# A change to a kernel

A Trainium2 kernel in raw Bass. Each change is traced through the code before it is run; then its result is given, and at the end why.

## The inputs

From the reference program:

~~~python
kernel_name = 'mk_cond_resid_d2_seqx_r8_54fb96'
~~~

The reference program's inputs, by name, type and shape:

~~~text
x: float32 [8, 256, 128]
cond_8: float32 [8, 8]
L0_cond_W_up: float32 [8, 256, 128]
L0_cond_b_up: float32 [8, 256]
L0_cond_W_gate: float32 [8, 256, 128]
L0_cond_b_gate: float32 [8, 256]
L0_cond_W_down: float32 [8, 128, 256]
L0_cond_b_down: float32 [8, 128]
L1_cond_skill_gate: float32 [8, 128, 512]
L1_cond_skill_up: float32 [8, 128, 512]
L1_cond_skill_down: float32 [8, 512, 128]
L1_cond_shared_gate: float32 [128, 512]
L1_cond_shared_up: float32 [128, 512]
L1_cond_shared_down: float32 [512, 128]
~~~

## The kernel

This version passes the check below.

~~~python
from contextlib import ExitStack
import concourse.bass as bass
from concourse import mybir
F32 = mybir.dt.float32
F32R = mybir.dt.float32r
U32 = mybir.dt.uint32
ALU = mybir.AluOpType
ACT = mybir.ActivationFunctionType
AXX = mybir.AxisListType.X
B, S, D = 8, 256, 128
E, TOP_K = 8, 2
H0, H1 = 256, 512
P = 128
C0, C1 = H0 // P, H1 // P
SCALE = 1.0 / 12
UP0, GATE0, DOWN0 = 0, H0, 2 * H0
BUP0 = DOWN0 + C0 * D
BGATE0 = BUP0 + C0
BDOWN0 = BGATE0 + C0
W0 = BUP0
R0 = BDOWN0 + 1
GATE1, UP1, DOWN1 = 0, H1, 2 * H1
W1 = DOWN1 + C1 * D
W0_PIECES = ((0, DOWN0), (DOWN0, W0))
W1_PIECES = ((0, DOWN1), (DOWN1, W1))
MLPS = TOP_K + 1
HALF = 2
STEPS = MLPS * C1 // HALF
H_RING = 3
PS_RING = 2
LAG = 2
AHEAD = 2
assert STEPS % H_RING == 0 and STEPS % PS_RING == 0
UP_AT, TANH_AT, SIGMOID_AT, SILU_AT, PRODUCT_AT, ROUND_AT, REST_AT, DOWN_AT = 1, 2, 2, 3, 4, 5, 5, 5
RESIDUAL_AT, X_HI_AT, X_LO_AT = 0, 1, 2
BIAS_AT = 1
ROUNDS_AT = {0: ("w0", 0), 1: (0, 0), 2: ("w0", 1), 3: (1, 0), 4: (0, 1), 5: (1, 1)}
WARM_UP = 28
def program(nc, x_t, cond, w0_packed, w1_packed, shared_packed, out_t):
    ctx = ExitStack()
    with ctx:
        def sb(name, shape, dt=F32):
            return ctx.enter_context(nc.sbuf_tensor(name, shape, dt))
        def ps(name):
            return ctx.enter_context(nc.psum_tensor(name, [P, 512], F32))
        def sem(name):
            return ctx.enter_context(nc.semaphore(name))
        cond_sb = sb("cond_sb", [P, B, E])
        top_v = sb("top_v", [P, B, E])
        top_i = sb("top_i", [P, B * E], U32)
        top_d = sb("top_d", [P, B, E])
        top_e = sb("top_e", [P, B, E])
        row_a = sb("row_a", [P, B])
        row_b = sb("row_b", [P, B])
        rw = sb("rw", [P, B, TOP_K])
        rw_n = sb("rw_n", [P, B, TOP_K])
        rw_t = sb("rw_t", [P, B, TOP_K])
        mix = sb("mix", [P, B * TOP_K])
        x = sb("x", [P, B * S])
        x_hi = sb("x_hi", [P, B * S], F32R)
        x_lo = sb("x_lo", [P, B * S], F32R)
        x1 = sb("x1", [P, B * S])
        x1_hi = sb("x1_hi", [P, B * S], F32R)
        x1_lo = sb("x1_lo", [P, B * S], F32R)
        w0_raw = [sb(f"w0_raw{j}", [P, R0]) for j in range(2)]
        w0_hi = [sb(f"w0_hi{j}", [P, W0], F32R) for j in range(2)]
        w0_lo = [sb(f"w0_lo{j}", [P, W0], F32R) for j in range(2)]
        bias0 = [sb(f"bias0_{j}", [P, R0 - BUP0]) for j in range(2)]
        half_bup0 = [sb(f"half_bup0_{j}", [P, C0]) for j in range(2)]
        w1_raw = [sb(f"w1_raw{k}", [P, W1]) for k in range(MLPS)]
        w1_hi = [sb(f"w1_hi{k}", [P, W1], F32R) for k in range(MLPS)]
        w1_lo = [sb(f"w1_lo{k}", [P, W1], F32R) for k in range(MLPS)]
        tanh0 = sb("tanh0", [P, C0 * S])
        sigmoid0 = sb("sigmoid0", [P, C0 * S])
        silu0 = [sb(f"silu0_{j}", [P, C0 * S]) for j in range(2)]
        h0 = [sb(f"h0_{j}", [P, C0 * S]) for j in range(2)]
        h0_hi = sb("h0_hi", [P, C0 * S], F32R)
        h0_lo = sb("h0_lo", [P, C0 * S], F32R)
        gelu_h = [sb(f"gelu_h1_{r}", [P, HALF * S]) for r in range(H_RING)]
        h = [sb(f"h1_{r}", [P, HALF * S]) for r in range(H_RING)]
        h_hi = [sb(f"h1_hi{r}", [P, HALF * S], F32R) for r in range(H_RING)]
        h_lo = [sb(f"h1_lo{r}", [P, HALF * S], F32R) for r in range(H_RING)]
        zeros_w = sb("zeros_w", [P, P], F32R)
        zeros_m = sb("zeros_m", [P, 512], F32R)
        table_in = sb("table_in", [P, 1])
        table_out = sb("table_out", [P, 2])
        gate1_ps = [ps(f"gate1_ps{r}") for r in range(PS_RING)]
        up1_ps = [ps(f"up1_ps{r}") for r in range(PS_RING)]
        out1_ps = ps("out1_ps")
        up0_ps, gate0_ps, out0_ps = ps("up0_ps"), ps("gate0_ps"), ps("out0_ps")
        def slot0(b):
            return int(isinstance(b, int) and b == 1)
        def loads0(b):
            return 1 if isinstance(b, int) and b < 2 else b
        def banks0(b):
            return (gate1_ps[1], up1_ps[1]) if slot0(b) else (up0_ps, gate0_ps)
        x_loaded = [sem(f"x_loaded{n}") for n in range(2)]
        w0_loaded = [sem(f"w0_loaded{j}") for j in range(2)]
        w1_loaded = [sem(f"w1_loaded{k}") for k in range(MLPS)]
        routed = sem("routed")
        route_step = sem("route_step")
        top_d_done = sem("top_d_done")
        top_e_done = sem("top_e_done")
        zeroed = sem("zeroed")
        x_hi_done = sem("x_hi_done")
        x_lo_first = sem("x_lo_first")
        x_lo_done = sem("x_lo_done")
        w0_hi_done = sem("w0_hi_done")
        w0_lo_first = sem("w0_lo_first")
        w0_lo_done = sem("w0_lo_done")
        bias0_ready = sem("bias0_ready")
        up0_ready = sem("up0_ready")
        gate0_ready = sem("gate0_ready")
        silu0_first = sem("silu0_first")
        tanh0_done = sem("tanh0_done")
        silu0_step = sem("silu0_step")
        h0_done = sem("h0_done")
        h0_hi_done = sem("h0_hi_done")
        h0_lo_done = sem("h0_lo_done")
        out0_ready = sem("out0_ready")
        x1_done = sem("x1_done")
        x1_hi_done = sem("x1_hi_done")
        x1_lo_done = sem("x1_lo_done")
        w1_hi_done = sem("w1_hi_done")
        w1_split = [[sem(f"w1_{what}_split{k}") for what in ("gate_up", "down")] for k in range(MLPS)]
        gate1_ready = sem("gate1_ready")
        up1_ready = sem("up1_ready")
        gelu_done = sem("gelu_done")
        h_done = sem("h_done")
        h_hi_done = sem("h_hi_done")
        h_lo_done = sem("h_lo_done")
        down_done = sem("down_done")
        y_done = sem("y_done")
        stored = sem("stored")
        cond_loaded = sem("cond_loaded")
        def row(t, b):
            return t[:, bass.ds(b * S, S)]
        def chunk(t, c):
            return t[:, c * S:(c + 1) * S]
        block = ctx.enter_context(nc.Block())
        @block.sync
        def _(sp):
            sp.dma_start(cond_sb[:, :, :].rearrange("p b e -> p (b e)"),
                         cond.partition_broadcast(P)).then_inc(cond_loaded, 16)
            def load0(b):
                sp.wait_ge(routed, b + 1)
                if b >= AHEAD:
                    if b == AHEAD:
                        sp.wait_ge(w0_lo_first, AHEAD + 1)
                        sp.wait_ge(bias0_ready, 2)
                    else:
                        sp.wait_ge(w0_lo_done, 2 * (b - AHEAD))
                        sp.wait_ge(bias0_ready, 2 * b)
                expert = sp.value_load(top_i[0:1, b * E:b * E + 1], min_val=0, max_val=E - 1)
                sp.dma_start(w0_raw[slot0(b)][:, :],
                             w0_packed[bass.ds(expert, 1), :, :].rearrange("e p n -> (e p) n")
                             ).then_inc(w0_loaded[slot0(b)], 16)
            def load1(b, k):
                sp.wait_ge(routed, b + 1)
                if b:
                    sp.wait_ge(w1_split[k][1], b)
                expert = sp.value_load(top_i[0:1, b * E + k:b * E + k + 1], min_val=0, max_val=E - 1)
                sp.dma_start(w1_raw[k][:, :],
                             w1_packed[bass.ds(expert, 1), :, :].rearrange("e p n -> (e p) n")
                             ).then_inc(w1_loaded[k], 16)
            def store(b):
                sp.wait_ge(y_done, b + 1)
                sp.dma_start(out_t[:, b * S:(b + 1) * S], row(x, b)).then_inc(stored, 16)
            for b in range(AHEAD):
                load0(b)
            for k in range(TOP_K):
                load1(0, k)
            sp.dma_start(x[:, AHEAD * S:B * S], x_t[:, AHEAD * S:B * S]).then_inc(x_loaded[1], 16)
            load0(AHEAD)
            sp.dma_start(w1_raw[TOP_K][:, :], shared_packed).then_inc(w1_loaded[TOP_K], 16)
            load1(1, 0)
            for b in range(B):
                if b + 1 < B:
                    load1(b + 1, 1)
                if b:
                    store(b - 1)
                if b + AHEAD + 1 < B:
                    load0(b + AHEAD + 1)
                if b + 2 < B:
                    load1(b + 2, 0)
            store(B - 1)
            sp.wait_ge(stored, 16 * B)
        @block.gpsimd
        def _(pool):
            def rest_w0(n, pieces):
                lo, hi = W0_PIECES[n]
                pool.wait_ge(w0_hi_done, pieces)
                nc.gpsimd.tensor_tensor(w0_lo[0][:, lo:hi], w0_raw[0][:, lo:hi], w0_hi[0][:, lo:hi].bitcast(F32),
                                        ALU.subtract).then_inc(w0_lo_done, 1)
            def rest_w1(k, n, pieces):
                lo, hi = W1_PIECES[n]
                pool.wait_ge(w1_hi_done, pieces)
                nc.gpsimd.tensor_tensor(w1_lo[k][:, lo:hi], w1_raw[k][:, lo:hi], w1_hi[k][:, lo:hi].bitcast(F32),
                                        ALU.subtract).then_inc(w1_split[k][n], 1)
            def rest_x(b):
                pool.wait_ge(x_hi_done, b - AHEAD + 2)
                nc.gpsimd.tensor_tensor(row(x_lo, b), row(x, b), row(x_hi, b).bitcast(F32),
                                        ALU.subtract).then_inc(x_lo_done, 1)
            def layer1(b, first=0, with0=True, with1=True):
                pieces1 = (b * TOP_K + MLPS) * 2
                for s in range(first, STEPS):
                    k, n = ROUNDS_AT[s]
                    if k == "w0" and with0:
                        rest_w0(n, (b + AHEAD) * 2 + n + 1)
                    elif k != "w0" and with1:
                        rest_w1(k, n, pieces1 + TOP_K * n + k + 1)
                    if first and 0 < s < B - AHEAD:
                        rest_x(AHEAD + s)
            for k in range(TOP_K):
                for n in range(2):
                    rest_w1(k, n, 2 * k + n + 1)
            rest_w1(TOP_K, 0, 2 * TOP_K + 1)
            rest_w0(0, AHEAD * 2 + 1)
            rest_x(AHEAD)
            rest_w1(TOP_K, 1, 2 * TOP_K + 2)
            layer1(0, first=1)
            with pool.Fori(1, B - AHEAD) as b:
                layer1(b)
            for b in range(B - AHEAD, B - 1):
                layer1(b, with0=False)
        @block.scalar
        def _(act):
            act.dma_start(x[:, 0:AHEAD * S], x_t[:, 0:AHEAD * S]).then_inc(x_loaded[0], 16)
            act.wait_ge(x_loaded[0], 16)
            nc.scalar.copy(x_hi[:, 0:AHEAD * S], x[:, 0:AHEAD * S]).then_inc(x_hi_done, 1)
            act.wait_ge(top_d_done, 1)
            nc.scalar.activation(top_e[:, :, :], top_d[:, :, :], ACT.Exp).then_inc(top_e_done, 1)
            act.wait_ge(zeroed, 1)
            nc.scalar.activation(table_out[:, 0:1], table_in[:, :], ACT.Silu)
            def round_x(b):
                if b == AHEAD:
                    act.wait_ge(x_loaded[1], 16)
                nc.scalar.copy(row(x_hi, b), row(x, b)).then_inc(x_hi_done, 1)
            def round_w0(b, n):
                j, (lo, hi) = slot0(b), W0_PIECES[n]
                if n == 0:
                    act.wait_ge(w0_loaded[j], loads0(b) * 16)
                if not isinstance(b, int) or b >= AHEAD:
                    act.wait_ge((gate0_ready, out0_ready)[n], b)
                nc.scalar.copy(w0_hi[j][:, lo:hi], w0_raw[j][:, lo:hi]).then_inc(w0_hi_done, 1)
            def round_w1(b, k, n, first=False):
                lo, hi = W1_PIECES[n]
                if n == 0:
                    act.wait_ge(w1_loaded[k], b * 16 + 16)
                if not first:
                    act.wait_ge((up1_ready, down_done)[n], (b - 1) * STEPS + 2 * (k + 1))
                nc.scalar.copy(w1_hi[k][:, lo:hi], w1_raw[k][:, lo:hi]).then_inc(w1_hi_done, 1)
            def silu(b):
                j, (up_ps, _) = slot0(b), banks0(b)
                act.wait_ge(bias0_ready, (b + 1) * 2)
                act.wait_ge(up0_ready, b + 1)
                for c in range(C0):
                    nc.scalar.activation(chunk(silu0[j], c), chunk(up_ps, c), ACT.Silu,
                                         bias=bias0[j][:, c:c + 1]).then_inc(silu0_first, 1)
            def half_tanh(b):
                j, (up_ps, _) = slot0(b), banks0(b)
                act.wait_ge(bias0_ready, (b + 1) * 2)
                act.wait_ge(up0_ready, b + 1)
                for c in range(C0):
                    ins = nc.scalar.activation(chunk(tanh0, c), chunk(up_ps, c), ACT.Tanh,
                                               bias=half_bup0[j][:, c:c + 1], scale=0.5)
                ins.then_inc(tanh0_done, 1)
            def round_h0(b):
                act.wait_ge(h0_done, (b + 1) * C0)
                act.wait_ge(out0_ready, b)
                nc.scalar.copy(h0_hi[:, :], h0[0][:, :]).then_inc(h0_hi_done, C0)
            def round_h0_first(b):
                if b:
                    act.wait_ge(out0_ready, b)
                for c in range(C0):
                    act.wait_ge(h0_done, b * C0 + c + 1)
                    nc.scalar.copy(chunk(h0_hi, c), chunk(h0[slot0(b)], c)).then_inc(h0_hi_done, 1)
            def gelu(n, s):
                act.wait_ge(gate1_ready, n + 1)
                nc.scalar.activation(gelu_h[s % H_RING][:, :], gate1_ps[s % PS_RING][:, :],
                                     ACT.Gelu_apprx_tanh).then_inc(gelu_done, 1)
            def round_h(n, s):
                act.wait_ge(h_done, n + 1)
                nc.scalar.copy(h_hi[s % H_RING][:, :], h[s % H_RING][:, :]).then_inc(h_hi_done, 1)
            def layer1(b, first=0, with0=True, last=False):
                for s in range(STEPS):
                    if s + 1 < STEPS or not last:
                        gelu(b * STEPS + s + 1, (s + 1) % STEPS)
                    round_h(b * STEPS + s, s)
                    if s == ROUND_AT and with0:
                        round_h0(b + AHEAD)
                    k, n = ROUNDS_AT[s]
                    if s < first:
                        pass
                    elif k == "w0" and with0:
                        round_w0(b + AHEAD, n)
                    elif k != "w0" and not last:
                        round_w1(b + 1, k, n)
                    if s == TANH_AT and with0:
                        half_tanh(b + AHEAD)
                    if first and 0 < s < B - AHEAD:
                        round_x(AHEAD + s)
            for n in range(2):
                for b in range(AHEAD):
                    round_w0(b, n)
            silu(0)
            round_h0_first(0)
            round_w1(0, 0, 0, first=True)
            silu(1)
            round_w1(0, 0, 1, first=True)
            round_h0_first(1)
            round_w1(0, 1, 0, first=True)
            nc.scalar.activation(table_out[:, 1:2], table_in[:, :], ACT.Gelu_apprx_tanh)
            round_w1(0, 1, 1, first=True)
            gelu(0, 0)
            round_w1(0, TOP_K, 0, first=True)
            round_w0(AHEAD, 0)
            round_x(AHEAD)
            round_w1(0, TOP_K, 1, first=True)
            layer1(0, first=1)
            with act.Fori(1, B - AHEAD) as b:
                layer1(b)
            for b in range(B - AHEAD, B):
                layer1(b, with0=False, last=b == B - 1)
        @block.vector
        def _(dve):
            nc.vector.memset(table_in[:, :], 0.0)
            nc.vector.memset(zeros_w[:, :].bitcast(F32), 0.0)
            nc.vector.memset(zeros_m[:, :].bitcast(F32), 0.0).then_inc(zeroed, 1)
            dve.wait_ge(cond_loaded, 16)
            steps = [0]
            def step(ins):
                ins.then_inc(route_step, 1)
                steps[0] += 1
                dve.wait_ge(route_step, steps[0])
            for b in range(B):
                step(nc.vector.max(top_v[:, b, :], cond_sb[:, b, :]))
                nc.vector.max_index(top_i[:, b * E:(b + 1) * E], top_v[:, b, :], cond_sb[:, b, :]).then_inc(routed, 1)
            nc.vector.tensor_tensor(top_d[:, :, :], top_v[:, :, :], top_v[:, :, 0:1].to_broadcast([P, B, E]),
                                    ALU.subtract).then_inc(top_d_done, 1)
            dve.wait_ge(x_hi_done, 1)
            nc.vector.tensor_tensor(x_lo[:, 0:AHEAD * S], x[:, 0:AHEAD * S], x_hi[:, 0:AHEAD * S].bitcast(F32),
                                    ALU.subtract).then_inc(x_lo_first, 1)
            def weigh():
                dve.wait_ge(top_e_done, 1)
                step(nc.vector.reduce_sum(row_a[:, :], top_e[:, :, :], AXX))
                step(nc.vector.reciprocal(row_b[:, :], row_a[:, :]))
                step(nc.vector.tensor_tensor(rw[:, :, :], top_e[:, :, 0:TOP_K],
                                             row_b[:, :].unsqueeze(2).to_broadcast([P, B, TOP_K]), ALU.mult))
                step(nc.vector.reduce_sum(row_a[:, :], rw[:, :, :], AXX))
                step(nc.vector.reciprocal(row_b[:, :], row_a[:, :]))
                step(nc.vector.tensor_tensor(rw_n[:, :, :], rw[:, :, :],
                                             row_b[:, :].unsqueeze(2).to_broadcast([P, B, TOP_K]), ALU.mult))
                step(nc.vector.tensor_scalar(rw_t[:, :, :], rw_n[:, :, :], 1.0 - SCALE, None, ALU.mult))
                step(nc.vector.scalar_tensor_tensor(mix[:, :].rearrange("p (b k) -> p b k", k=TOP_K), rw_n[:, :, :],
                                                    SCALE, rw_t[:, :, :], ALU.mult, ALU.add))
            def rest_w0(b, n):
                lo, hi = W0_PIECES[n]
                dve.wait_ge(w0_hi_done, AHEAD * n + b + 1)
                nc.vector.tensor_tensor(w0_lo[b][:, lo:hi], w0_raw[b][:, lo:hi],
                                        w0_hi[b][:, lo:hi].bitcast(F32), ALU.subtract).then_inc(w0_lo_first, 1)
            def copy_bias(b):
                j = slot0(b)
                dve.wait_ge(w0_loaded[j], loads0(b) * 16)
                nc.vector.tensor_copy(bias0[j][:, :], w0_raw[j][:, BUP0:R0]).then_inc(bias0_ready, 1)
                nc.vector.tensor_scalar(half_bup0[j][:, :], w0_raw[j][:, BUP0:BUP0 + C0], 0.5, None,
                                        ALU.mult).then_inc(bias0_ready, 1)
            def sigmoid(b):
                dve.wait_ge(tanh0_done, b - AHEAD + 1)
                nc.vector.tensor_scalar(sigmoid0[:, :], tanh0[:, :], 0.5, 0.5, ALU.mult, ALU.add
                                        ).then_inc(silu0_step, 1)
            def silu(b):
                j, (up_ps, _) = slot0(b), banks0(b)
                dve.wait_ge(silu0_step, (b - AHEAD) * 2 + 1)
                for c in range(C0):
                    ins = nc.vector.scalar_tensor_tensor(chunk(silu0[0], c), chunk(up_ps, c), bias0[j][:, c:c + 1],
                                                         chunk(sigmoid0, c), ALU.add, ALU.mult)
                ins.then_inc(silu0_step, 1)
            def product0(b):
                j, (_, gate_ps) = slot0(b), banks0(b)
                dve.wait_ge(gate0_ready, b + 1)
                for c in range(C0):
                    if isinstance(b, int) and b < AHEAD:
                        dve.wait_ge(silu0_first, b * C0 + c + 1)
                    elif c == 0:
                        dve.wait_ge(silu0_step, (b - AHEAD) * 2 + 2)
                    nc.vector.scalar_tensor_tensor(chunk(h0[slot0(b)], c), chunk(gate_ps, c),
                                                   bias0[j][:, C0 + c:C0 + c + 1],
                                                   chunk(silu0[j], c), ALU.add, ALU.mult).then_inc(h0_done, 1)
            def rest_h0(b):
                dve.wait_ge(h0_hi_done, (b + 1) * C0)
                nc.vector.tensor_tensor(h0_lo[:, :], h0[0][:, :], h0_hi[:, :].bitcast(F32),
                                        ALU.subtract).then_inc(h0_lo_done, C0)
            def rest_h0_first(b):
                for c in range(C0):
                    dve.wait_ge(h0_hi_done, b * C0 + c + 1)
                    nc.vector.tensor_tensor(chunk(h0_lo, c), chunk(h0[slot0(b)], c), chunk(h0_hi, c).bitcast(F32),
                                            ALU.subtract).then_inc(h0_lo_done, 1)
            def residual0(b):
                dve.wait_ge(out0_ready, b + 1)
                nc.vector.scalar_tensor_tensor(row(x1, b), out0_ps[:, 0:S], bias0[slot0(b)][:, 2 * C0:2 * C0 + 1],
                                               row(x, b), ALU.add, ALU.add).then_inc(x1_done, 1)
            def round_x1(b):
                dve.wait_ge(x1_done, b + 1)
                nc.vector.tensor_copy(row(x1_hi, b), row(x1, b)).then_inc(x1_hi_done, 1)
            def rest_x1(b):
                dve.wait_ge(x1_hi_done, b + 1)
                nc.vector.tensor_tensor(row(x1_lo, b), row(x1, b), row(x1_hi, b).bitcast(F32),
                                        ALU.subtract).then_inc(x1_lo_done, 1)
            def product(n, b, s):
                r, k = s % H_RING, s * HALF // C1
                dve.wait_ge(up1_ready, n + 1)
                dve.wait_ge(gelu_done, n + 1)
                if k < TOP_K:
                    ins = nc.vector.scalar_tensor_tensor(h[r][:, :], gelu_h[r][:, :],
                                                         mix[:, bass.ds(b * TOP_K + k, 1)],
                                                         up1_ps[s % PS_RING][:, :], ALU.mult, ALU.mult)
                else:
                    ins = nc.vector.tensor_tensor(h[r][:, :], gelu_h[r][:, :], up1_ps[s % PS_RING][:, :], ALU.mult)
                ins.then_inc(h_done, 1)
            def rest_h(n, r):
                dve.wait_ge(h_hi_done, n + 1)
                nc.vector.tensor_tensor(h_lo[r][:, :], h[r][:, :], h_hi[r][:, :].bitcast(F32),
                                        ALU.subtract).then_inc(h_lo_done, 1)
            def residual1(b):
                dve.wait_ge(down_done, (b + 1) * STEPS)
                nc.vector.tensor_tensor(row(x, b), out1_ps[:, 0:S], row(x1, b), ALU.add).then_inc(y_done, 1)
            def layer1(b, first=False, residual=True, with0=True, last=False):
                for s in range(STEPS):
                    if s < STEPS - 1:
                        product(b * STEPS + s + 1, b, s + 1)
                    elif not last:
                        product((b + 1) * STEPS, b + 1, 0)
                    rest_h(b * STEPS + s, s % H_RING)
                    if s == 0 and not first:
                        residual1(b - 1)
                    if residual:
                        if s == RESIDUAL_AT:
                            residual0(b + 1)
                        if s == X_HI_AT:
                            round_x1(b + 1)
                        if s == X_LO_AT:
                            rest_x1(b + 1)
                    if with0:
                        if s == BIAS_AT:
                            copy_bias(b + AHEAD)
                        if s == SIGMOID_AT:
                            sigmoid(b + AHEAD)
                        if s == SILU_AT:
                            silu(b + AHEAD)
                        if s == PRODUCT_AT:
                            product0(b + AHEAD)
                        if s == REST_AT:
                            rest_h0(b + AHEAD)
            rest_w0(0, 0)
            copy_bias(0)
            rest_w0(1, 0)
            copy_bias(1)
            for b in range(AHEAD):
                rest_w0(b, 1)
            product0(0)
            rest_h0_first(0)
            product0(1)
            residual0(0)
            round_x1(0)
            rest_x1(0)
            rest_h0_first(1)
            weigh()
            product(0, 0, 0)
            layer1(0, first=True)
            with dve.Fori(1, B - AHEAD) as b:
                layer1(b)
            layer1(B - 2, with0=False)
            layer1(B - 1, residual=False, with0=False, last=True)
            residual1(B - 1)
        @block.tensor
        def _(pe):
            def product3(out, w_hi, w_lo, m_hi, m_lo, start, stop):
                nc.tensor.matmul(out, w_hi, m_hi, start=start, stop=False)
                nc.tensor.matmul(out, w_hi, m_lo, start=False, stop=False)
                return nc.tensor.matmul(out, w_lo, m_hi, start=False, stop=stop)
            def wait_w0(b, n):
                if isinstance(b, int) and b < AHEAD:
                    pe.wait_ge(w0_lo_first, AHEAD * n + b + 1)
                else:
                    pe.wait_ge(w0_lo_done, (b - AHEAD) * 2 + n + 1)
            def up0_first():
                pe.wait_ge(x_lo_first, 1)
                pe.wait_ge(w0_hi_done, 1)
                m_hi, m_lo = row(x_hi, 0), row(x_lo, 0)
                for bank, at in zip(banks0(0), (UP0, GATE0)):
                    w_hi = w0_hi[0][:, at:at + P]
                    nc.tensor.matmul(chunk(bank, 0), w_hi, m_hi, start=True, stop=False)
                    nc.tensor.matmul(chunk(bank, 0), w_hi, m_lo, start=False, stop=False)
                wait_w0(0, 0)
                for bank, at, ready in zip(banks0(0), (UP0, GATE0), (up0_ready, gate0_ready)):
                    nc.tensor.matmul(chunk(bank, 0), w0_lo[0][:, at:at + P], m_hi, start=False, stop=True)
                    for c in range(1, C0):
                        cols = slice(at + c * P, at + (c + 1) * P)
                        last = product3(chunk(bank, c), w0_hi[0][:, cols], w0_lo[0][:, cols], m_hi, m_lo, True, True)
                    last.then_inc(ready, 1)
            def up0(b):
                j = slot0(b)
                wait_w0(b, 0)
                for bank, at, ready in zip(banks0(b), (UP0, GATE0), (up0_ready, gate0_ready)):
                    for c in range(C0):
                        cols = slice(at + c * P, at + (c + 1) * P)
                        last = product3(chunk(bank, c), w0_hi[j][:, cols], w0_lo[j][:, cols],
                                        row(x_hi, b), row(x_lo, b), True, True)
                    last.then_inc(ready, 1)
            def down0(b):
                j = slot0(b)
                wait_w0(b, 1)
                for c in range(C0):
                    if isinstance(b, int) and b < AHEAD:
                        pe.wait_ge(h0_lo_done, b * C0 + c + 1)
                    elif c == 0:
                        pe.wait_ge(h0_lo_done, (b + 1) * C0)
                    cols = slice(DOWN0 + c * D, DOWN0 + (c + 1) * D)
                    last = product3(out0_ps[:, 0:S], w0_hi[j][:, cols], w0_lo[j][:, cols],
                                    chunk(h0_hi, c), chunk(h0_lo, c), c == 0, c == C0 - 1)
                last.then_inc(out0_ready, 1)
            def up1(n, b, s, first=False):
                k, half = s * HALF // C1, s % (C1 // HALF)
                if s == 0:
                    pe.wait_ge(x1_lo_done, b + 1)
                if half == 0:
                    pe.wait_ge(w1_split[k][0], b + 1 if k < TOP_K else 1)
                if not first:
                    pe.wait_ge(gelu_done, n - PS_RING + 1)
                    pe.wait_ge(h_done, n - PS_RING + 1)
                for bank, at, ready in ((gate1_ps[s % PS_RING], GATE1, gate1_ready),
                                        (up1_ps[s % PS_RING], UP1, up1_ready)):
                    for c in range(HALF):
                        lo = at + (half * HALF + c) * P
                        last = product3(chunk(bank, c), w1_hi[k][:, lo:lo + P], w1_lo[k][:, lo:lo + P],
                                        row(x1_hi, b), row(x1_lo, b), True, True)
                    last.then_inc(ready, 1)
            def down1(n, b, s, first=False):
                r, k, half = s % H_RING, s * HALF // C1, s % (C1 // HALF)
                if s == 0 and not first:
                    pe.wait_ge(y_done, b)
                if half == 0:
                    pe.wait_ge(w1_split[k][1], b + 1 if k < TOP_K else 1)
                pe.wait_ge(h_lo_done, n + 1)
                for c in range(HALF):
                    lo = DOWN1 + (half * HALF + c) * D
                    last = product3(out1_ps[:, 0:S], w1_hi[k][:, lo:lo + D], w1_lo[k][:, lo:lo + D],
                                    chunk(h_hi[r], c), chunk(h_lo[r], c),
                                    s == 0 and c == 0, s == STEPS - 1 and c == HALF - 1)
                last.then_inc(down_done, 1)
            def layer1(b, first=False, with0=True, last=False):
                for s in range(STEPS):
                    ahead = s + LAG
                    if ahead < STEPS:
                        up1(b * STEPS + ahead, b, ahead)
                    elif not last:
                        up1((b + 1) * STEPS + ahead - STEPS, b + 1, ahead - STEPS)
                    down1(b * STEPS + s, b, s, first)
                    if s == UP_AT and with0:
                        pe.wait_ge(x_lo_done, b + 1)
                        up0(b + AHEAD)
                    if s == DOWN_AT and with0:
                        down0(b + AHEAD)
            pe.wait_ge(zeroed, 1)
            for _ in range(WARM_UP):
                nc.tensor.matmul(out1_ps[:, :], zeros_w[:, :], zeros_m[:, :], start=True, stop=True)
            up0_first()
            up0(1)
            down0(0)
            up1(0, 0, 0, first=True)
            down0(1)
            up1(1, 0, 1, first=True)
            layer1(0, first=True)
            with pe.Fori(1, B - AHEAD) as b:
                layer1(b)
            for b in range(B - AHEAD, B):
                layer1(b, with0=False, last=b == B - 1)
def kernel(x, cond_8, L0_cond_W_up, L0_cond_b_up, L0_cond_W_gate, L0_cond_b_gate, L0_cond_W_down, L0_cond_b_down,
           L1_cond_skill_gate, L1_cond_skill_up, L1_cond_skill_down,
           L1_cond_shared_gate, L1_cond_shared_up, L1_cond_shared_down):
    import numpy as np
    import concourse.bacc as bacc
    from concourse.bass_utils import run_bass_kernel_spmd
    def chunks_to_columns(w, parts):
        *lead, rows, n = w.shape
        w = w.reshape(*lead, parts, rows // parts, n)
        return np.moveaxis(w, -3, -2).reshape(*lead, rows // parts, parts * n)
    x_t = np.ascontiguousarray(np.asarray(x).reshape(B * S, D).T)
    cond = np.ascontiguousarray(np.asarray(cond_8).reshape(B * E))
    w0 = np.concatenate([
        np.swapaxes(np.asarray(L0_cond_W_up), 1, 2),
        np.swapaxes(np.asarray(L0_cond_W_gate), 1, 2),
        chunks_to_columns(np.swapaxes(np.asarray(L0_cond_W_down), 1, 2), C0),
        chunks_to_columns(np.asarray(L0_cond_b_up)[:, :, None], C0),
        chunks_to_columns(np.asarray(L0_cond_b_gate)[:, :, None], C0),
        np.asarray(L0_cond_b_down)[:, :, None],
    ], axis=-1)
    w1 = np.concatenate([np.asarray(L1_cond_skill_gate), np.asarray(L1_cond_skill_up),
                         chunks_to_columns(np.asarray(L1_cond_skill_down), C1)], axis=-1)
    shared = np.concatenate([np.asarray(L1_cond_shared_gate), np.asarray(L1_cond_shared_up),
                             chunks_to_columns(np.asarray(L1_cond_shared_down), C1)], axis=-1)
    arrays = {"x_t": x_t, "cond": cond, "w0": w0, "w1": w1, "shared": shared}
    arrays = {name: np.ascontiguousarray(a) for name, a in arrays.items()}
    nc = bacc.Bacc("TRN2", target_bir_lowering=False, num_devices=1)
    ins = [nc.dram_tensor(name, a.shape, mybir.dt.from_np(a.dtype), kind="ExternalInput").ap()
           for name, a in arrays.items()]
    out = nc.dram_tensor("out_t", (D, B * S), F32, kind="ExternalOutput").ap()
    program(nc, *ins, out)
    got = run_bass_kernel_spmd(nc, [arrays], core_ids=[0]).results[0]["out_t"]
    return np.ascontiguousarray(got.T).reshape(B, S, D)
~~~

## The check

Each version is built for the chip and then run in the instruction-level simulator with its race detector on. The run must end, and the outputs must be finite and agree with the reference within bounds. A version can fail by a data race, a semaphore race, a deadlock, NaN or inf, wrong values, a read of memory that it has not written, or a refusal by the build. The simulator fills memory that was never written with NaN and refuses most reads of bytes that still belong to an earlier tile.

## Change 1, to the kernel above

~~~diff
--- before.py
+++ after.py
@@ -19,12 +19,13 @@
 BDOWN0 = BGATE0 + C0
 W0 = BUP0
 R0 = BDOWN0 + 1
-GATE1, UP1, DOWN1 = 0, H1, 2 * H1
+HALF = 2
+DOWN1 = 2 * H1
 W1 = DOWN1 + C1 * D
 W0_PIECES = ((0, DOWN0), (DOWN0, W0))
 W1_PIECES = ((0, DOWN1), (DOWN1, W1))
+SHARED_PIECES = ((0, DOWN1 // 2), (DOWN1 // 2, DOWN1), (DOWN1, W1))
 MLPS = TOP_K + 1
-HALF = 2
 STEPS = MLPS * C1 // HALF
 H_RING = 3
 PS_RING = 2
@@ -34,8 +35,10 @@
 UP_AT, TANH_AT, SIGMOID_AT, SILU_AT, PRODUCT_AT, ROUND_AT, REST_AT, DOWN_AT = 1, 2, 2, 3, 4, 5, 5, 5
 RESIDUAL_AT, X_HI_AT, X_LO_AT = 0, 1, 2
 BIAS_AT = 1
-ROUNDS_AT = {0: ("w0", 0), 1: (0, 0), 2: ("w0", 1), 3: (1, 0), 4: (0, 1), 5: (1, 1)}
-WARM_UP = 28
+W0_AT = {0: 0, 2: 1}
+W1_AT = {0: (2, 1, 0), 3: (1, 0, 1), 4: (2, 0, 1), 5: (1, 1, 1)}
+EARLY_X = AHEAD + 1
+WARM_UP = 18
 def program(nc, x_t, cond, w0_packed, w1_packed, shared_packed, out_t):
     ctx = ExitStack()
     with ctx:
@@ -96,6 +99,7 @@
             return (gate1_ps[1], up1_ps[1]) if slot0(b) else (up0_ps, gate0_ps)
         x_loaded = [sem(f"x_loaded{n}") for n in range(2)]
         w0_loaded = [sem(f"w0_loaded{j}") for j in range(2)]
+        shared_loaded = [sem(f"shared_loaded{n}") for n in range(len(SHARED_PIECES))]
         w1_loaded = [sem(f"w1_loaded{k}") for k in range(MLPS)]
         routed = sem("routed")
         route_step = sem("route_step")
@@ -121,6 +125,7 @@
         x1_done = sem("x1_done")
         x1_hi_done = sem("x1_hi_done")
         x1_lo_done = sem("x1_lo_done")
+        shared_hi_done = sem("shared_hi_done")
         w1_hi_done = sem("w1_hi_done")
         w1_split = [[sem(f"w1_{what}_split{k}") for what in ("gate_up", "down")] for k in range(MLPS)]
         gate1_ready = sem("gate1_ready")
@@ -142,6 +147,11 @@
         def _(sp):
             sp.dma_start(cond_sb[:, :, :].rearrange("p b e -> p (b e)"),
                          cond.partition_broadcast(P)).then_inc(cond_loaded, 16)
+            def load_shared(n):
+                lo, hi = SHARED_PIECES[n]
+                sp.dma_start(w1_raw[0][:, lo:hi], shared_packed[:, lo:hi]).then_inc(shared_loaded[n], 16)
+            for n in range(2):
+                load_shared(n)
             def load0(b):
                 sp.wait_ge(routed, b + 1)
                 if b >= AHEAD:
@@ -159,7 +169,7 @@
                 sp.wait_ge(routed, b + 1)
                 if b:
                     sp.wait_ge(w1_split[k][1], b)
-                expert = sp.value_load(top_i[0:1, b * E + k:b * E + k + 1], min_val=0, max_val=E - 1)
+                expert = sp.value_load(top_i[0:1, b * E + k - 1:b * E + k], min_val=0, max_val=E - 1)
                 sp.dma_start(w1_raw[k][:, :],
                              w1_packed[bass.ds(expert, 1), :, :].rearrange("e p n -> (e p) n")
                              ).then_inc(w1_loaded[k], 16)
@@ -168,21 +178,19 @@
                 sp.dma_start(out_t[:, b * S:(b + 1) * S], row(x, b)).then_inc(stored, 16)
             for b in range(AHEAD):
                 load0(b)
-            for k in range(TOP_K):
-                load1(0, k)
-            sp.dma_start(x[:, AHEAD * S:B * S], x_t[:, AHEAD * S:B * S]).then_inc(x_loaded[1], 16)
+            load_shared(2)
+            load1(0, 1)
             load0(AHEAD)
-            sp.dma_start(w1_raw[TOP_K][:, :], shared_packed).then_inc(w1_loaded[TOP_K], 16)
-            load1(1, 0)
+            load1(0, 2)
+            sp.dma_start(x[:, EARLY_X * S:B * S], x_t[:, EARLY_X * S:B * S]).then_inc(x_loaded[1], 16)
             for b in range(B):
+                if b:
+                    store(b - 1)
                 if b + 1 < B:
                     load1(b + 1, 1)
-                if b:
-                    store(b - 1)
+                    load1(b + 1, 2)
                 if b + AHEAD + 1 < B:
                     load0(b + AHEAD + 1)
-                if b + 2 < B:
-                    load1(b + 2, 0)
             store(B - 1)
             sp.wait_ge(stored, 16 * B)
         @block.gpsimd
@@ -192,48 +200,54 @@
                 pool.wait_ge(w0_hi_done, pieces)
                 nc.gpsimd.tensor_tensor(w0_lo[0][:, lo:hi], w0_raw[0][:, lo:hi], w0_hi[0][:, lo:hi].bitcast(F32),
                                         ALU.subtract).then_inc(w0_lo_done, 1)
+            def rest_shared(n):
+                lo, hi = SHARED_PIECES[n]
+                pool.wait_ge(shared_hi_done, n + 1)
+                nc.gpsimd.tensor_tensor(w1_lo[0][:, lo:hi], w1_raw[0][:, lo:hi], w1_hi[0][:, lo:hi].bitcast(F32),
+                                        ALU.subtract).then_inc(w1_split[0][n // 2], 1)
             def rest_w1(k, n, pieces):
                 lo, hi = W1_PIECES[n]
                 pool.wait_ge(w1_hi_done, pieces)
                 nc.gpsimd.tensor_tensor(w1_lo[k][:, lo:hi], w1_raw[k][:, lo:hi], w1_hi[k][:, lo:hi].bitcast(F32),
                                         ALU.subtract).then_inc(w1_split[k][n], 1)
             def rest_x(b):
-                pool.wait_ge(x_hi_done, b - AHEAD + 2)
+                pool.wait_ge(x_hi_done, b - EARLY_X + 2)
                 nc.gpsimd.tensor_tensor(row(x_lo, b), row(x, b), row(x_hi, b).bitcast(F32),
                                         ALU.subtract).then_inc(x_lo_done, 1)
-            def layer1(b, first=0, with0=True, with1=True):
-                pieces1 = (b * TOP_K + MLPS) * 2
-                for s in range(first, STEPS):
-                    k, n = ROUNDS_AT[s]
-                    if k == "w0" and with0:
-                        rest_w0(n, (b + AHEAD) * 2 + n + 1)
-                    elif k != "w0" and with1:
-                        rest_w1(k, n, pieces1 + TOP_K * n + k + 1)
-                    if first and 0 < s < B - AHEAD:
-                        rest_x(AHEAD + s)
-            for k in range(TOP_K):
-                for n in range(2):
-                    rest_w1(k, n, 2 * k + n + 1)
-            rest_w1(TOP_K, 0, 2 * TOP_K + 1)
+            def layer1(b, first=False, with0=True, last=False):
+                pieces = b * len(W1_AT) + len(W1_AT)
+                for s in range(STEPS):
+                    if s in W1_AT:
+                        k, n, ahead = W1_AT[s]
+                        if not ahead or not last:
+                            rest_w1(k, n, pieces + sorted(W1_AT).index(s))
+                    if s in W0_AT and with0 and not (first and s == 0):
+                        rest_w0(W0_AT[s], (b + AHEAD) * 2 + W0_AT[s] + 1)
+                    if first and s < B - EARLY_X:
+                        rest_x(EARLY_X + s)
+            for n in range(2):
+                rest_shared(n)
+            rest_shared(2)
+            rest_w1(1, 0, 1)
             rest_w0(0, AHEAD * 2 + 1)
-            rest_x(AHEAD)
-            rest_w1(TOP_K, 1, 2 * TOP_K + 2)
-            layer1(0, first=1)
+            rest_w1(1, 1, 2)
+            rest_w1(2, 0, 3)
+            layer1(0, first=True)
             with pool.Fori(1, B - AHEAD) as b:
                 layer1(b)
-            for b in range(B - AHEAD, B - 1):
-                layer1(b, with0=False)
+            for b in range(B - AHEAD, B):
+                layer1(b, with0=False, last=b == B - 1)
         @block.scalar
         def _(act):
-            act.dma_start(x[:, 0:AHEAD * S], x_t[:, 0:AHEAD * S]).then_inc(x_loaded[0], 16)
+            act.dma_start(x[:, 0:EARLY_X * S], x_t[:, 0:EARLY_X * S]).then_inc(x_loaded[0], 16)
             act.wait_ge(x_loaded[0], 16)
-            nc.scalar.copy(x_hi[:, 0:AHEAD * S], x[:, 0:AHEAD * S]).then_inc(x_hi_done, 1)
+            nc.scalar.copy(x_hi[:, 0:EARLY_X * S], x[:, 0:EARLY_X * S]).then_inc(x_hi_done, 1)
             act.wait_ge(top_d_done, 1)
             nc.scalar.activation(top_e[:, :, :], top_d[:, :, :], ACT.Exp).then_inc(top_e_done, 1)
             act.wait_ge(zeroed, 1)
             nc.scalar.activation(table_out[:, 0:1], table_in[:, :], ACT.Silu)
             def round_x(b):
-                if b == AHEAD:
+                if b == EARLY_X:
                     act.wait_ge(x_loaded[1], 16)
                 nc.scalar.copy(row(x_hi, b), row(x, b)).then_inc(x_hi_done, 1)
             def round_w0(b, n):
@@ -282,42 +296,37 @@
             def round_h(n, s):
                 act.wait_ge(h_done, n + 1)
                 nc.scalar.copy(h_hi[s % H_RING][:, :], h[s % H_RING][:, :]).then_inc(h_hi_done, 1)
-            def layer1(b, first=0, with0=True, last=False):
+            def layer1(b, first=False, with0=True, last=False):
                 for s in range(STEPS):
                     if s + 1 < STEPS or not last:
                         gelu(b * STEPS + s + 1, (s + 1) % STEPS)
                     round_h(b * STEPS + s, s)
                     if s == ROUND_AT and with0:
                         round_h0(b + AHEAD)
-                    k, n = ROUNDS_AT[s]
-                    if s < first:
-                        pass
-                    elif k == "w0" and with0:
-                        round_w0(b + AHEAD, n)
-                    elif k != "w0" and not last:
-                        round_w1(b + 1, k, n)
+                    if s in W1_AT:
+                        k, n, ahead = W1_AT[s]
+                        if not ahead or not last:
+                            round_w1(b + ahead, k, n, first=b + ahead == 0 if first else False)
+                    if s in W0_AT and with0 and not (first and s == 0):
+                        round_w0(b + AHEAD, W0_AT[s])
                     if s == TANH_AT and with0:
                         half_tanh(b + AHEAD)
-                    if first and 0 < s < B - AHEAD:
-                        round_x(AHEAD + s)
+                    if first and s < B - EARLY_X:
+                        round_x(EARLY_X + s)
             for n in range(2):
                 for b in range(AHEAD):
                     round_w0(b, n)
             silu(0)
             round_h0_first(0)
-            round_w1(0, 0, 0, first=True)
             silu(1)
-            round_w1(0, 0, 1, first=True)
-            round_h0_first(1)
             round_w1(0, 1, 0, first=True)
             nc.scalar.activation(table_out[:, 1:2], table_in[:, :], ACT.Gelu_apprx_tanh)
+            gelu(0, 0)
+            round_h0_first(1)
+            round_w0(AHEAD, 0)
             round_w1(0, 1, 1, first=True)
-            gelu(0, 0)
-            round_w1(0, TOP_K, 0, first=True)
-            round_w0(AHEAD, 0)
-            round_x(AHEAD)
-            round_w1(0, TOP_K, 1, first=True)
-            layer1(0, first=1)
+            round_w1(0, 2, 0, first=True)
+            layer1(0, first=True)
             with act.Fori(1, B - AHEAD) as b:
                 layer1(b)
             for b in range(B - AHEAD, B):
@@ -339,8 +348,12 @@
             nc.vector.tensor_tensor(top_d[:, :, :], top_v[:, :, :], top_v[:, :, 0:1].to_broadcast([P, B, E]),
                                     ALU.subtract).then_inc(top_d_done, 1)
             dve.wait_ge(x_hi_done, 1)
-            nc.vector.tensor_tensor(x_lo[:, 0:AHEAD * S], x[:, 0:AHEAD * S], x_hi[:, 0:AHEAD * S].bitcast(F32),
+            nc.vector.tensor_tensor(x_lo[:, 0:EARLY_X * S], x[:, 0:EARLY_X * S], x_hi[:, 0:EARLY_X * S].bitcast(F32),
                                     ALU.subtract).then_inc(x_lo_first, 1)
+            def round_shared(n):
+                lo, hi = SHARED_PIECES[n]
+                dve.wait_ge(shared_loaded[n], 16)
+                nc.vector.tensor_copy(w1_hi[0][:, lo:hi], w1_raw[0][:, lo:hi]).then_inc(shared_hi_done, 1)
             def weigh():
                 dve.wait_ge(top_e_done, 1)
                 step(nc.vector.reduce_sum(row_a[:, :], top_e[:, :, :], AXX))
@@ -411,9 +424,9 @@
                 r, k = s % H_RING, s * HALF // C1
                 dve.wait_ge(up1_ready, n + 1)
                 dve.wait_ge(gelu_done, n + 1)
-                if k < TOP_K:
+                if k:
                     ins = nc.vector.scalar_tensor_tensor(h[r][:, :], gelu_h[r][:, :],
-                                                         mix[:, bass.ds(b * TOP_K + k, 1)],
+                                                         mix[:, bass.ds(b * TOP_K + k - 1, 1)],
                                                          up1_ps[s % PS_RING][:, :], ALU.mult, ALU.mult)
                 else:
                     ins = nc.vector.tensor_tensor(h[r][:, :], gelu_h[r][:, :], up1_ps[s % PS_RING][:, :], ALU.mult)
@@ -427,6 +440,8 @@
                 nc.vector.tensor_tensor(row(x, b), out1_ps[:, 0:S], row(x1, b), ALU.add).then_inc(y_done, 1)
             def layer1(b, first=False, residual=True, with0=True, last=False):
                 for s in range(STEPS):
+                    if first and s == 1:
+                        weigh()
                     if s < STEPS - 1:
                         product(b * STEPS + s + 1, b, s + 1)
                     elif not last:
@@ -452,6 +467,8 @@
                             product0(b + AHEAD)
                         if s == REST_AT:
                             rest_h0(b + AHEAD)
+            for n in range(2):
+                round_shared(n)
             rest_w0(0, 0)
             copy_bias(0)
             rest_w0(1, 0)
@@ -460,13 +477,13 @@
                 rest_w0(b, 1)
             product0(0)
             rest_h0_first(0)
-            product0(1)
+            round_shared(2)
             residual0(0)
             round_x1(0)
             rest_x1(0)
+            product0(1)
+            product(0, 0, 0)
             rest_h0_first(1)
-            weigh()
-            product(0, 0, 0)
             layer1(0, first=True)
             with dve.Fori(1, B - AHEAD) as b:
                 layer1(b)
@@ -524,15 +541,18 @@
                 k, half = s * HALF // C1, s % (C1 // HALF)
                 if s == 0:
                     pe.wait_ge(x1_lo_done, b + 1)
-                if half == 0:
-                    pe.wait_ge(w1_split[k][0], b + 1 if k < TOP_K else 1)
+                if k == 0:
+                    pe.wait_ge(w1_split[0][0], half + 1)
+                elif half == 0:
+                    pe.wait_ge(w1_split[k][0], b + 1)
                 if not first:
                     pe.wait_ge(gelu_done, n - PS_RING + 1)
                     pe.wait_ge(h_done, n - PS_RING + 1)
-                for bank, at, ready in ((gate1_ps[s % PS_RING], GATE1, gate1_ready),
-                                        (up1_ps[s % PS_RING], UP1, up1_ready)):
+                gate = half * 2 * HALF * P
+                for bank, at, ready in ((gate1_ps[s % PS_RING], gate, gate1_ready),
+                                        (up1_ps[s % PS_RING], gate + HALF * P, up1_ready)):
                     for c in range(HALF):
-                        lo = at + (half * HALF + c) * P
+                        lo = at + c * P
                         last = product3(chunk(bank, c), w1_hi[k][:, lo:lo + P], w1_lo[k][:, lo:lo + P],
                                         row(x1_hi, b), row(x1_lo, b), True, True)
                     last.then_inc(ready, 1)
@@ -541,7 +561,7 @@
                 if s == 0 and not first:
                     pe.wait_ge(y_done, b)
                 if half == 0:
-                    pe.wait_ge(w1_split[k][1], b + 1 if k < TOP_K else 1)
+                    pe.wait_ge(w1_split[k][1], b + 1 if k else 1)
                 pe.wait_ge(h_lo_done, n + 1)
                 for c in range(HALF):
                     lo = DOWN1 + (half * HALF + c) * D
@@ -558,7 +578,8 @@
                         up1((b + 1) * STEPS + ahead - STEPS, b + 1, ahead - STEPS)
                     down1(b * STEPS + s, b, s, first)
                     if s == UP_AT and with0:
-                        pe.wait_ge(x_lo_done, b + 1)
+                        if not first:
+                            pe.wait_ge(x_lo_done, b)
                         up0(b + AHEAD)
                     if s == DOWN_AT and with0:
                         down0(b + AHEAD)
@@ -569,8 +590,10 @@
             up0(1)
             down0(0)
             up1(0, 0, 0, first=True)
+            pe.wait_ge(silu0_first, AHEAD * C0)
+            pe.wait_ge(h0_done, AHEAD * C0)
+            up1(1, 0, 1, first=True)
             down0(1)
-            up1(1, 0, 1, first=True)
             layer1(0, first=True)
             with pe.Fori(1, B - AHEAD) as b:
                 layer1(b)
@@ -596,10 +619,12 @@
         chunks_to_columns(np.asarray(L0_cond_b_gate)[:, :, None], C0),
         np.asarray(L0_cond_b_down)[:, :, None],
     ], axis=-1)
-    w1 = np.concatenate([np.asarray(L1_cond_skill_gate), np.asarray(L1_cond_skill_up),
-                         chunks_to_columns(np.asarray(L1_cond_skill_down), C1)], axis=-1)
-    shared = np.concatenate([np.asarray(L1_cond_shared_gate), np.asarray(L1_cond_shared_up),
-                             chunks_to_columns(np.asarray(L1_cond_shared_down), C1)], axis=-1)
+    def pack1(gate, up, down):
+        gate, up, down, half = np.asarray(gate), np.asarray(up), np.asarray(down), HALF * P
+        return np.concatenate([part[..., at:at + half] for at in range(0, H1, half) for part in (gate, up)]
+                              + [chunks_to_columns(down, C1)], axis=-1)
+    w1 = pack1(L1_cond_skill_gate, L1_cond_skill_up, L1_cond_skill_down)
+    shared = pack1(L1_cond_shared_gate, L1_cond_shared_up, L1_cond_shared_down)
     arrays = {"x_t": x_t, "cond": cond, "w0": w0, "w1": w1, "shared": shared}
     arrays = {name: np.ascontiguousarray(a) for name, a in arrays.items()}
     nc = bacc.Bacc("TRN2", target_bir_lowering=False, num_devices=1)
~~~

### Trace

1. The diff in order.
- Constants: `HALF` moves up; `GATE1, UP1` go; `SHARED_PIECES` = (0,512),(512,1024),(1024,1536); `W0_AT`, `W1_AT`, `EARLY_X`=3; `WARM_UP` 18.
- Semaphores `shared_loaded[3]`, `shared_hi_done`.
- SP: shared weights go to `w1_raw[0]` in three pieces; `load1` serves k=1,2; x split at batch 3; order changed.
- Pool: `rest_shared`, `rest_x` and `layer1` recounted.
- ACT: x_hi covers 3 batches; `layer1` uses `W1_AT`; prologue reordered.
- DVE: `round_shared`, mix index k-1, `weigh()` moved into `layer1`, prologue reordered.
- PE: `up1` waits and offsets, `down1` wait, x_lo wait, prologue reordered.
- Host: `pack1`.

2. Packing. `pack1` gives gate[0:256], up[0:256], gate[256:512], up[256:512], down, so 1536 columns. `up1` has gate = half*512 and up at +256, chunks of 128. Half 0 reads columns 0..511, half 1 reads 512..1023. `shared_packed` is 2-D, `part[..., at:]` suits both ranks. Layout agrees.

3. Index of experts. k=1 reads `top_i[b*E]`, k=2 reads `top_i[b*E+1]`; mix uses `b*TOP_K+k-1`. k=0 is unweighted. These match.

4. w1_hi_done counts on ACT. Prologue: (1,0)=1, (1,1)=2, (2,0)=3. `layer1(b)` adds four in the order s=0:(2,1,b), s=3:(1,0,b+1), s=4:(2,0,b+1), s=5:(1,1,b+1). Pool waits `4b+4+index`: b=0 gives 4,5,6,7; b=1 gives 8..11. After the prologue's 3, s=0 is the 4th. Last b=7: only s=0, wait 32; ACT total is 3+7*4+1=32. Pool prologue: 1,2,3. Counts agree. The single producer is ACT, so the counts are met in order.

5. `round_w1` guards. The call passes `first=b + ahead == 0 if first else False`, parsed as (b+ahead==0) if first. b=0, s=0: first True, no guard. In n==0, the load wait is `w1_loaded[k] >= b*16+16` with b+1. For n=1 there is no load wait, but n=0 of the same batch ran earlier on ACT: (2,0,b) at s=4 of b-1 then (2,1,b) at s=0 of b. In order.
Guard n=0, argument b'=b+1: `up1_ready >= b*6+2(k+1)`: k=1 gives 6b+4, all up1 of k=1 (s=2,3) done; k=2 gives 6b+6. n=1: `down_done >= (b'-1)*6+2(k+1)`; (2,1,b) at s=0 waits down_done >= 6(b-1)+6=6b, PE's previous batch finished. (1,1,b+1) at s=5 waits 6b+4, satisfied by s=3.
Does w1_hi rewriting also wait for Pool's previous read of w1_hi? PE reads follow `w1_split`, which follows Pool, so up1_ready covers Pool. For w1_lo, Pool writes after w1_hi_done, which followed the guard. Closed.

6. Deadlock at these guards. At ACT layer1(b), s=4, `up1_ready >= 6b+6` means PE up1 for s=5, issued at loop s=3 of PE. That needs gelu_done and h_done >= n-1 = 6b+4, gelu of s=3, done on ACT at s=2, and product(3) likewise. PE at s=3 must have passed down1 s=0..2 with h_lo 6b+3, which needs round_h(2). Fine. At ACT s=3 for (1,0): 6b+4 is met earlier. At s=5 for (1,1): down_done 6b+4 needs down1 s=3, h_lo for s=3; round_h(3) is done at ACT s=3. Fine. At s=0 for (2,1,b): down_done 6b needs rest_h of the prior s=5, done. But PE down1(5) of b-1 comes after up1(6b+1), needing gelu 6b and h_done 6b, held. Fine.

7. Consumers. `down1` k=2 at s=4 waits `w1_split[2][1] >= b+1`, produced at s=0. up1 for k=1 of b+1 is s=2, issued at PE's s=0 of b+1; the split came at s=3 of b. Shared: `w1_split[0][0]` gets n=0,1 (n//2=0) so counts 2, and half+1 is met by Pool's in-order pieces; [0][1] gets 1. In layer1 loops k=0 half=0 waits 1, half=1 waits 2, constants. down1 k=0 waits 1.

8. SP loads. `load1(b,k)` waits `w1_split[k][1] >= b`: raw of b-1 fully split. Pool's order for k=2: (2,0,b-1) precedes (2,1,b-1), so [1] covers both raw readers on Pool; are Pool's two instructions ordered in completion? The n=0 split lands before PE's up1 that raised `up1_ready`/`down_done` prior to ACT's (2,1). For k=1: (1,0) then (1,1), spaced likewise; prologue w1_split[1][0], [1][1] sit apart with rest_w0 between, same engine queue and same partitions per core. ACT's read of raw is covered by Pool's wait. SP deadlock: loop trip b waits store(b-1) y_done >= b first, then load1(b+1,1) waits `w1_split[1][1] >= b+1`, load1(b+1,2) waits `w1_split[2][1] >= b+1`, produced at layer1(b) s=0. ACT needs the k=1 load at s=3. y_done >= b is raised at DVE layer1(b) s=0, needing down_done 6b, independent of these loads. Good.
load0(b+3) waits `w0_lo_done >= 2(b+1)`, from round (b+2) at layer1(b) s=2, and bias at s=1. It is behind load1(b+1,2), which needs only s=0. Fine.

9. Prologue SP: load0(0), load0(1), shared 2, load1(0,1), load0(2), load1(0,2), x rest. load0(2) waits w0_lo_first>=3 and bias0_ready>=2. DVE first does round_shared(0),(1), loads already issued, then rest_w0. No cycle. w0_lo_first 3 covers both pieces of batch 0: order (0,0),(1,0),(0,1). Yes.
w0_raw[0] is also read by ACT's rounds, covered by w0_hi_done.

10. x counts. x_hi_done: 1 for batches 0..2, then round_x(3+s) for s<5, i.e. 3..7. Pool waits b-1: b=3 gives 2. x_lo_done: rest_x(3)=1. PE up0(b+2), b>=1 waits x_lo_done>=b: batch 3 needs 1. b=5: batch 7 needs 5. b=0: batch 2 from x_lo_first, waited in `up0_first`. residual0 reads x on DVE: residual0(0) x batch 0, after x_hi_done; residual0(3) reads row 3 loaded through x_loaded[1]. It waits out0_ready 4, down0(3), whose up0 waited x_lo_done, covered.

11. x1 row and banks in the prologue. `up1(1,0,1)` writes gate1_ps[1], up1_ps[1], which up0(1) used. PE waits silu0_first>=4 (silu(1) on ACT reads gate1_ps[1]) and h0_done>=4 (product0(1) reads up1_ps[1]). DVE's product0(1) comes after residual0(0); that waits out0_ready 1, from down0(0), before the new waits. OK. up1(0,0,0) uses banks index 0, free; it waits x1_lo_done 1, set before product0(1). Closed.
down0(1) writes out0_ps after residual0(0) has read it: x1_lo_done>=1 covers that read.

12. Prologue cycles. DVE: product(0,0,0) waits up1_ready 1, gelu_done 1. ACT: silu(1), round_w1(0,1,0) waits load (0,1), table activation, gelu(0) on gate1_ready 1, then round_h0_first(1) waits h0_done 4 and out0_ready 1. DVE rest_h0_first(1) follows. PE up1(0) needs w1_split[0][0]>=1 from Pool rest_shared(0). Pool's rest_shared(2) waits shared_hi_done 3: DVE round_shared(2) waits its load, which SP issues after load0(0),(1). No cycle. ACT's round_w0(2,0) waits w0_loaded[0]>=32 and gate0_ready>=2; load0(2) is behind load1(0,1), ungated. h0_hi overwrite by round_h0_first(1) after out0_ready 1; h0_lo is overwritten after h0_hi_done, same chain. h0_hi and h0_lo hold for down0(1).
ACT round_w1(0,2,0) waits load (0,2), which SP issues behind load0(2) and its waits on w0_lo_first and bias0_ready, both raised early on DVE. Pool: (1,0), w0, (1,1), (2,0) matches ACT's possible order, with separate semaphores.

13. `weigh()` at DVE layer1(0) s=1, before product(2) which is the first k=1. At s=0, product(1) is k=0 and unweighted. rest_h(0) precedes. `steps` count continues at build order: 8 steps in the routing, then 8. The last instruction steps and waits, so mix is visible. `top_e_done` is from ACT early. Good.

14. Same-bank overlaps: `banks0(2)` = up0_ps/gate0_ps, written by up0(2) at s=1. Readers of batch 0: silu(0), product0(0), covered by down0(0)'s h0_lo_done. silu0[0] for batch 2 is written on DVE after DVE's h0_hi_done waits in rest_h0_first(0), which cover product0(0) through ACT's h0_done waits. round_w0(2,1) at s=2 waits out0_ready>=2, after down0(1). w0_hi[0] n=0 waits gate0_ready 2, beyond up0(0). h0[0] for batch 2 is rewritten after ACT's and DVE's reads of batch 0; h0_lo_done via up0's chain stands.
Is bias0[0] overwritten by copy_bias(2) at DVE s=1 while read by silu(0) on ACT? product0(0) waited silu0_first. residual0(0) read it earlier on DVE, waited through x1_done. half_bup0[0] has no earlier reader.

15. x row store: residual1 writes row(x,b) after Pool/ACT reads of it. Row 0: x_lo_first observed? That read is on DVE, and DVE's own wait on x1_done in round_x1(0), a later DVE increment, covers it. The readers of row 2 of x for x_hi/x_lo are ACT and DVE, long done. PE wait x_lo_first covers x_lo; x1_hi fine. The second x DMA writes columns from batch 3, disjoint from ACT's DMA 0..2.

16. Race detector on `shared_hi_done` and shared raw: three pieces, disjoint columns, separate load semaphores. DVE tensor_copy F32 to F32R is a rounding write, used already by `round_x1`. Pool subtract uses SBUF only. `w1_loaded[0]`, unused, is harmless. Pool's Fori wait `b*4+4+index` is an affine register expression; ACT's guard `(b+ahead-1)*STEPS + ...` is too. In Fori `first` is False, so the conditional is skipped. PE `pe.wait_ge(x_lo_done, b)` takes a loop value.
For row 3+, PE waits `x_lo_done` only, and this implies x_hi.

17. Forecast: no fault found. The riskiest new access is `up1(1, 0, 1)` overwriting the banks of `up0(1)`, closed by the two waits on `silu0_first` and `h0_done` at 4. Next comes the (2,1,b) round inside its own batch, closed by `down_done >= 6b`. What is left is a missed ordering in the reordered prologue.

Verdict before the run: it passes the check (chance of passing: 84 in 100).

### Result

The version passed the check.

## Why change 1 passed

A near version failed with a data race:

~~~text
PsumBankConflict: PSUM bank conflict (core 0): PE WRITE(gate1_ps1) and the earlier Activation READ(gate1_ps1) both use PSUM bank 1, partitions 0-31, and nothing orders them: the earlier instruction is Activation instruction #14 and engine PE is only synchronized with Activation instructions through #12.
Prior Instruction I-569 : ACT Activation out=[dt.float32@silu0_1_set+256:[[512, 128], [1, 256]]] in=[dt.float32@gate1_ps1_set+256:[[512, 128], [1, 256]], dt.float32@bias0_1_set+1:[[5, 128], [1, 1]], 1, 0] func=ActivationFunctionType.Silu  update:S[silu0_first]++1
[cut]
~~~

From that version to this one:

~~~diff
--- before.py
+++ after.py
@@ -591,4 +591,6 @@
             down0(0)
             up1(0, 0, 0, first=True)
+            pe.wait_ge(silu0_first, AHEAD * C0)
+            pe.wait_ge(h0_done, AHEAD * C0)
             up1(1, 0, 1, first=True)
             down0(1)
~~~

The change moves `up1(1, 0, 1, first=True)` ahead of `down0(1)`. That call writes `gate1_ps[1]` and `up1_ps[1]`, the banks that `banks0(1)` lends to batch 1 of layer 0. They are still read by `silu(1)` on ACT and `product0(1)` on DVE. Before the change, `down0(1)` came first, and its `h0_lo_done` waits (3, then 4) covered both readers. With `first=True`, `up1` skips its own `gelu_done` and `h_done` waits. `pe.wait_ge(silu0_first, AHEAD * C0)` and `pe.wait_ge(h0_done, AHEAD * C0)`, both 4, restore the order.

The near version lacks only these two lines. Its message pairs PE's write of `gate1_ps1` with I-569, a Silu at offset 256, which is chunk 1 of `silu(1)` and ACT #14. PE was ordered only through #12, likely the last copy of `round_h0_first(0)`, reached through `down0(0)`. The DVE read of `up1_ps[1]` was equally open there, though the message does not name it. The rule comes from the message and from the Trainium skill's PSUM page: two engines on one bank and quadrant must be ordered.

The trace in hindsight. The forecast was right. Step 11 decided it: it names both readers of the lent banks and closes each with a wait of 4, which the near version's failure confirms for the ACT reader. One reason in step 8 is false: it says that the n=0 split lands before a PE `up1` that ACT's n=1 round waits for. ACT's round (2,1,b) waits only `down_done >= 6b`, and PE's first `up1` that waits for the (2,0,b) split is s=4 of batch b, issued later. The k=1 pair, which step 8 calls spaced likewise, has no such wait either. The step's conclusion stands on Pool's order alone. Recounted: `w1_hi_done` ends at 3 + 7*4 + 1 = 32, Pool's last wait; `rest_x(3)` waits `x_hi_done` 2; `up0` of batch 7 waits `x_lo_done` 5. The pass settles for the checker the doubt left in step 17 about the reordered prologue. Step 8's reuse of `w1_raw[1]` and `w1_raw[2]` rests on each Q7 core finishing its share of one Pool instruction before the next; a simulator pass does not prove that on the chip. That either bank wait alone would fail is not run; `product0(1)` itself waits `silu0_first` up to 4.

To carry over. When a PE write is moved ahead of a call whose waits covered the previous readers of a shared PSUM bank, list every ACT and DVE reader of that bank and find the wait that now orders each one, above all where a `first=True` flag skips the usual waits.
